# First hand-synchronised version of the whole macaron block: FFN, three-part bf16 causal attention and second FFN, with its five engine programs and its SBUF overlay

A Trainium2 kernel in raw Bass, reviewed for correctness before it was run.

## The reference

~~~python
import numpy as np
import jax
import jax.numpy as jnp
def _softmax(x, axis=-1):
    return jax.nn.softmax(x, axis=axis)
def _gelu(x):
    return jax.nn.gelu(x, approximate=True)
def _silu(x):
    return jax.nn.silu(x)
def _sigmoid(x):
    return jax.nn.sigmoid(x)
def _layernorm(x, axis=-1, eps=1e-05):
    m = jnp.mean(x, axis=axis, keepdims=True)
    v = jnp.var(x, axis=axis, keepdims=True)
    return (x - m) / jnp.sqrt(v + eps)
def _scatter_add(tgt, idx, src, axis=0):
    return tgt.at[idx].add(src)
def _segment_sum(src, seg, n):
    return jax.ops.segment_sum(src, seg, n)
kernel_name = 'mk_macaron_d1_jaxref_r8_21c69f'
def setup_inputs(seed: int=0):
    np.random.seed(seed)
    _w = jnp.asarray
    def _L0_attn_setup():
        import jax, jax.numpy as jnp
        import numpy as np
        HIDDEN = 256
        HEADS = 16
        HEAD_DIM = HIDDEN // HEADS
        key = jax.random.key(seed)
        kx, kq, kk, kv, ko = jax.random.split(key, 5)
        s = 1.0 / np.sqrt(HIDDEN)
        return {'x': jax.random.normal(kx, (2, 256, HIDDEN), dtype=jnp.float32), 'Wq': jax.random.normal(kq, (HIDDEN, HIDDEN), dtype=jnp.float32) * s, 'Wk': jax.random.normal(kk, (HIDDEN, HIDDEN), dtype=jnp.float32) * s, 'Wv': jax.random.normal(kv, (HIDDEN, HIDDEN), dtype=jnp.float32) * s, 'Wo': jax.random.normal(ko, (HIDDEN, HIDDEN), dtype=jnp.float32) * s}
    _L0_attn_in = _L0_attn_setup()
    def _L0_ffn_setup():
        import jax, jax.numpy as jnp
        import numpy as np
        HID = 256
        INTER = 1024
        NEXP = 8
        TOPK = 2
        EPS = 1e-05
        def _mock_fused_moe(x, selected_experts, routing_weights, expert_weight):
            y = jnp.einsum('bsh,hd->bsd', x, expert_weight)
            scale = routing_weights.sum(axis=-1, keepdims=True)
            return y * scale
        key = jax.random.key(seed)
        ks = jax.random.split(key, 6)
        s = lambda fan_in: 1.0 / np.sqrt(fan_in)
        return {'hidden_states': jax.random.normal(ks[0], (4, 512, HID), dtype=jnp.float32), 'gate_w': jax.random.uniform(ks[1], (HID, NEXP), jnp.float32, -s(HID), s(HID)), 'up_w': jax.random.uniform(ks[2], (HID, INTER), jnp.float32, -s(HID), s(HID)), 'down_w': jax.random.uniform(ks[3], (INTER, HID), jnp.float32, -s(INTER), s(INTER)), 'expert_weight': jax.random.normal(ks[4], (HID, HID), dtype=jnp.float32), 'ln_gamma': jnp.ones((HID,), jnp.float32), 'ln_beta': jnp.zeros((HID,), jnp.float32)}
    _L0_ffn_in = _L0_ffn_setup()
    _d = {'L0_attn_x': _L0_attn_in['x'], 'L0_attn_Wq': _L0_attn_in['Wq'], 'L0_attn_Wk': _L0_attn_in['Wk'], 'L0_attn_Wv': _L0_attn_in['Wv'], 'L0_attn_Wo': _L0_attn_in['Wo'], 'L0_ffn_gate_w': _L0_ffn_in['gate_w'], 'L0_ffn_up_w': _L0_ffn_in['up_w'], 'L0_ffn_down_w': _L0_ffn_in['down_w'], 'L0_ffn_expert_weight': _L0_ffn_in['expert_weight'], 'L0_ffn_ln_gamma': _L0_ffn_in['ln_gamma'], 'L0_ffn_ln_beta': _L0_ffn_in['ln_beta']}
    _x0 = _d['L0_attn_x']
    _d['L0_attn_x'] = jax.random.normal(jax.random.fold_in(jax.random.key(seed), 1), (1, 2048, 256), dtype=_x0.dtype)
    del _x0
    return _d
def reference(L0_attn_x, L0_attn_Wq, L0_attn_Wk, L0_attn_Wv, L0_attn_Wo, L0_ffn_gate_w, L0_ffn_up_w, L0_ffn_down_w, L0_ffn_expert_weight, L0_ffn_ln_gamma, L0_ffn_ln_beta):
    def _L0_attn_ref(x, Wq, Wk, Wv, Wo):
        import jax, jax.numpy as jnp
        import numpy as np
        HIDDEN = 256
        HEADS = 16
        HEAD_DIM = HIDDEN // HEADS
        b, s, _ = x.shape
        def split_heads(t):
            return t.reshape(b, s, HEADS, HEAD_DIM).transpose(0, 2, 1, 3)
        Q = split_heads(x @ Wq.T)
        K = split_heads(x @ Wk.T)
        V = split_heads(x @ Wv.T)
        scores = jnp.einsum('bhqd,bhkd->bhqk', Q, K) / jnp.sqrt(jnp.float32(HEAD_DIM))
        causal = jnp.tril(jnp.ones((s, s), dtype=bool))
        scores = jnp.where(causal, scores, jnp.float32(-jnp.inf))
        attn = jax.nn.softmax(scores, axis=-1)
        out = jnp.einsum('bhqk,bhkd->bhqd', attn, V)
        out = out.transpose(0, 2, 1, 3).reshape(b, s, HIDDEN)
        return out @ Wo.T
    def _L0_ffn_ref(hidden_states, gate_w, up_w, down_w, expert_weight, ln_gamma, ln_beta):
        import jax, jax.numpy as jnp
        import numpy as np
        HID = 256
        INTER = 1024
        NEXP = 8
        TOPK = 2
        EPS = 1e-05
        def _mock_fused_moe(x, selected_experts, routing_weights, expert_weight):
            y = jnp.einsum('bsh,hd->bsd', x, expert_weight)
            scale = routing_weights.sum(axis=-1, keepdims=True)
            return y * scale
        residuals = hidden_states
        logits = jnp.einsum('bsh,he->bse', hidden_states, gate_w)
        routing_weights, selected_experts = jax.lax.top_k(logits, TOPK)
        h = jnp.einsum('bsh,hi->bsi', residuals, up_w)
        h = jnp.square(jax.nn.relu(h))
        shared_out = jnp.einsum('bsi,ih->bsh', h, down_w)
        moe_out = _mock_fused_moe(hidden_states, selected_experts, routing_weights, expert_weight)
        y = shared_out + moe_out
        mu = y.mean(axis=-1, keepdims=True)
        var = jnp.mean(jnp.square(y - mu), axis=-1, keepdims=True)
        return (y - mu) * jax.lax.rsqrt(var + EPS) * ln_gamma + ln_beta
    x = L0_attn_x
    x = x + 0.5 * _L0_ffn_ref(_layernorm(x, axis=-1), L0_ffn_gate_w, L0_ffn_up_w, L0_ffn_down_w, L0_ffn_expert_weight, L0_ffn_ln_gamma, L0_ffn_ln_beta)
    x = x + _L0_attn_ref(_layernorm(x, axis=-1), L0_attn_Wq, L0_attn_Wk, L0_attn_Wv, L0_attn_Wo)
    x = x + 0.5 * _L0_ffn_ref(_layernorm(x, axis=-1), L0_ffn_gate_w, L0_ffn_up_w, L0_ffn_down_w, L0_ffn_expert_weight, L0_ffn_ln_gamma, L0_ffn_ln_beta)
    return x
_drawn_inputs = setup_inputs
def setup_inputs(seed=0):
    import zlib
    import numpy as np
    out = dict(_drawn_inputs(seed))
    spreads = {'L0_ffn_ln_gamma': (1.0, 0.2), 'L0_ffn_ln_beta': (0.0, 0.1)}
    factors = {}
    for name, (base, spread) in spreads.items():
        noise = np.random.default_rng([zlib.crc32(name.encode()), seed]).standard_normal(out[name].shape)
        drawn = base * np.exp(spread * noise) if base else spread * noise
        out[name] = jnp.asarray(drawn.astype(out[name].dtype))
    for name, factor in factors.items():
        out[name] = (out[name] * factor).astype(out[name].dtype)
    return out
~~~

## The kernel

A first version; none has passed the check yet.

The kernel computes half-step FFN, causal attention and half-step FFN for 2048 tokens in one launch, with every semaphore placed by hand. FFN products use hi/lo float32r splits. Q and K are split into three bf16 parts, staged through DRAM and stacked on 96 contraction rows, with three more rows that subtract the row maximum. The phases share SBUF by overlaying Q, K, V and the softmax scratch on FFN and projection buffers that are already dead, and a precomputed `PLAN` fixes the order of attention work on each engine.

~~~python
from contextlib import ExitStack
import concourse.bass as bass
from concourse import mybir
F32 = mybir.dt.float32
F32R = mybir.dt.float32r
BF16 = mybir.dt.bfloat16
ALU = mybir.AluOpType
ACT = mybir.ActivationFunctionType
AX = mybir.AxisListType
P = 128
S = 2048
D = 256
I = 1024
E = 8
H = 16
DH = D // H
KC = D // P
IC = I // P
CH = 512
NC = S // CH
TC = CH // P
NT = S // P
G = 4
NG = H // G
YW = D + E
PARTS = 6 * DH
NSH = 3
EPS = 1e-5
LOWEST = -3.0e38
SCALE = float(DH) ** -0.5
KB = 1024
UNITS = [(c, g) for c in range(NC) for g in range(NG)]
NU = len(UNITS)
STEPS = [(u, kt) for u, (c, g) in enumerate(UNITS) for kt in range(TC * c + TC)]
FIRST = [sum(TC * c + TC for c, _ in UNITS[:u]) for u in range(NU + 1)]
PIECES = [(u, i, ch, pair) for u, (c, g) in enumerate(UNITS) for i in range(TC) for ch in range(c + 1) for pair in range(2)]
LEAD = 4
def attention_plan():
    plan, done = [], [0]
    later = {}
    def at(step, *event):
        later.setdefault(min(step, len(STEPS) + 99), []).append(event)
    def pieces(until):
        while done[0] < min(until, len(PIECES)):
            u = PIECES[done[0]][0]
            plan.append(("max", done[0]))
            done[0] += 1
            for w in list(turning):
                turning[w] -= 1
                if not turning[w]:
                    plan.append(("turn", w))
                    del turning[w]
                    sending[w] = 5
            if done[0] == len(PIECES) or PIECES[done[0]][0] != u:
                plan.append(("top", u))
                turning[u] = 2
    turning, sending = {}, {}
    def tick(force=False):
        for w in list(turning):
            if done[0] == len(PIECES):
                plan.append(("turn", w))
                del turning[w]
                sending[w] = 5
        for w in list(sending):
            sending[w] -= 1
            if not sending[w] or force:
                plan.append(("rows", w))
                del sending[w]
    for u, (c, g) in enumerate(UNITS):
        at(FIRST[u + 1] + 3, "inv", u)
        at(FIRST[u + 1] + 6, "norm", u)
        if g == NG - 1:
            at(FIRST[u + 1] + 7, "proj", (c, 0))
            at(FIRST[u + 1] + 7, "proj", (c, 1))
    pieces(2 * (FIRST[1] + LEAD))
    tick(True)
    for s, (u, kt) in enumerate(STEPS):
        n = FIRST[u + 1] - FIRST[u]
        n_next = FIRST[u + 2] - FIRST[u + 1] if u + 2 <= NU else 0
        base = 2 * (FIRST[u + 1] + LEAD)
        k = s - FIRST[u]
        aim = [base + (2 * n_next * (4 * k + x)) // (4 * n) for x in (2, 4)]
        plan.append(("exp", (s, 0)))
        tick()
        plan.append(("exp", (s, 1)))
        tick()
        pieces(aim[0])
        plan.append(("exp", (s, 2)))
        tick()
        if s:
            plan.append(("pv", s - 1))
        plan.append(("exp", (s, 3)))
        tick()
        if s and STEPS[s - 1][0] != u:
            plan.append(("acc", u - 1))
        pieces(aim[1])
        plan.extend(later.pop(s, []))
    plan.append(("pv", len(STEPS) - 1))
    plan.append(("acc", NU - 1))
    for s in sorted(later):
        plan.extend(later[s])
    return plan
PLAN = attention_plan()
def slots_of(plan):
    uses = [e for e in plan if e[0] in ("max", "turn", "proj")]
    return {e: z for z, e in enumerate(uses)}
SLOT = slots_of(PLAN)
PROJECTED = [SLOT[("proj", (c, 1))] + 1 for c in range(NC)]
LAST_PIECE = [max(n for n, p in enumerate(PIECES) if p[0] == u) for u in range(NU)]
def build(nc, x_in, wqT, wkT, wvT, woT, gate_w, up_w, down_w, expert_w, gamma, beta, out):
    def at(name, kb, shape, dt):
        return nc.alloc_sbuf_tensor_at(name, shape, dt, offset=16512 + int(kb * KB))
    with ExitStack() as ctx:
        def sem(name):
            return ctx.enter_context(nc.semaphore(name))
        ident = at("ident", 0, [P, P], F32)
        mask = at("mask", 0.5, [P, P], F32)
        wo = at("wo", 1, [P, NG, D], F32)
        gam = at("gam", 5, [P, D], F32)
        bet = at("bet", 6, [P, D], F32)
        small = 7 * KB
        def tiny(name, shape, dt=F32):
            nonlocal small
            size = 4 if dt == F32 else 2
            for k in shape[1:]:
                size *= k
            t = at(name, small / KB, shape, dt)
            small += -(-size // 32) * 32
            return t
        eps_t = tiny("eps_t", [P, 1])
        stat = tiny("stat", [P, TC, 6])
        mv = tiny("mv", [P, TC, 2])
        sd = tiny("sd", [P, TC])
        rs = tiny("rs", [P, TC])
        stat2 = tiny("stat2", [P, 6])
        mv2 = tiny("mv2", [P, 2, 2])
        sd2 = tiny("sd2", [P, 2])
        rs2 = tiny("rs2", [P, 2])
        top8 = tiny("top8", [P, 8])
        route = tiny("route", [P, 2])
        assert small <= 8 * KB
        WU, WD, WG = KC * I, IC * D, KC * YW
        wall = at("wall", 8, [P, 2 * (WU + WD + WG)], F32R)
        wu = [wall[:, k * WU:(k + 1) * WU].rearrange("p (c n) -> p c n", c=KC) for k in range(2)]
        o = 2 * WU
        wd = [wall[:, o + k * WD:o + (k + 1) * WD].rearrange("p (c n) -> p c n", c=IC) for k in range(2)]
        o += 2 * WD
        wg = [wall[:, o + k * WG:o + (k + 1) * WG].rearrange("p (c n) -> p c n", c=KC) for k in range(2)]
        x = at("x", 45, [P, NT, D], F32)
        xn = at("xn", 61, [P, 2, TC, D], F32)
        xT = [[at(f"xT{b}{k}", 69 + 8 * b + 4 * k, [P, KC, CH], F32R) for k in range(2)] for b in range(2)]
        hT = [at(f"hT{k}", 85 + 16 * k, [P, IC, CH], F32R) for k in range(2)]
        relu = at("relu", 117, [P, 2, CH], F32)
        sq = at("sq", 121, [P, 2, CH], F32)
        moe = at("moe", 125, [P, 2, D], F32)
        y = at("y", 127, [P, 2, D], F32)
        yh = at("yh", 129, [P, 2, D], F32)
        raw_u = at("raw_u", 133, [P, KC, I], F32)
        raw_d = at("raw_d", 141, [P, IC, D], F32)
        raw_g = at("raw_g", 149, [P, KC, YW], F32)
        wp = [[at(f"wp{m}{k}", 154 + 4 * m + 2 * k, [P, KC, D], F32R) for k in range(2)] for m in range(3)]
        xq = at("xq", 166, [P, 2, TC, D], F32)
        xqn = at("xqn", 174, [P, TC, D], F32)
        xqT = [[at(f"xqT{b}{k}", 178 + 8 * b + 4 * k, [P, KC, CH], F32R) for k in range(2)] for b in range(2)]
        parts = at("parts", 194, [P, 2, 3, CH], BF16)
        rest = at("rest", 200, [P, 2, CH], F32)
        Q = at("Q", 8, [P, NC, H, CH], BF16)
        K = at("K", 72, [P, H, S], BF16)
        V = at("V", 136, [P, NT, H, DH + 1], F32)
        pr = at("pr", 154, [P, 3, G, CH], F32)
        att = at("att", 178, [P, NG, CH], F32)
        rb = at("rb", 186, [P, 2, CH], F32)
        x1t = at("x1t", 190, [P, TC, D], F32)
        mxp = at("mxp", 194, [P, 3, NC + 1, G, TC], F32)
        mcol = at("mcol", 195, [P, 2, G * TC], F32)
        mrow = at("mrow", 195.25, [G * TC, 2, NSH, P], BF16)
        mrest = at("mrest", 196.75, [G * TC, 2, P], F32)
        ones = at("ones", 197.75, [NSH, S], BF16)
        den = at("den", 201.75, [32, 2, 64], F32)
        inv = at("inv", 202.25, [32, 2, 64], F32)
        raw_w = at("raw_w", 194, [P, 3, KC, D], F32)
        ps = ctx.enter_context(nc.psum_tensor("ps", [P, 8, CH], F32))
        wall_d = nc.dram_tensor("wall_d", (P, 2 * (WU + WD + WG)), F32).ap()
        x1_d = nc.dram_tensor("x1_d", (S, D), F32).ap()
        x2_d = nc.dram_tensor("x2_d", (S, D), F32).ap()
        part_d = nc.dram_tensor("part_d", (2, 3, D, S), BF16).ap()
        den_d = nc.dram_tensor("den_d", (NU, G * CH), F32).ap()
        inv_d = nc.dram_tensor("inv_d", (NU, G * CH), F32).ap()
        def rows(ap, c):
            return ap[c * CH:(c + 1) * CH, :].rearrange("(t p) d -> p t d", p=P)
        x_loaded = [[sem(f"x_loaded{f}{c}") for c in range(NC)] for f in range(2)]
        wu_loaded, wd_loaded, wg_loaded, wp_loaded, wo_loaded, gb_loaded = (sem(n) for n in ("wu_loaded", "wd_loaded", "wg_loaded", "wp_loaded", "wo_loaded", "gb_loaded"))
        consts_ready = sem("consts_ready")
        w_hi, w_lo = sem("w_hi"), sem("w_lo")
        wall_stored, wall_back = sem("wall_stored"), sem("wall_back")
        gb_ready = sem("gb_ready")
        eps_ready = sem("eps_ready")
        dve = sem("dve")
        pool = sem("pool")
        mv_ready, sd_ready, xn_ready = sem("mv_ready"), sem("sd_ready"), sem("xn_ready")
        turned, xT_hi, xT_lo = sem("turned"), sem("xT_hi"), sem("xT_lo")
        up_done, relu_done, sq_done, hi_done, lo_done = (sem(n) for n in ("up_done", "relu_done", "sq_done", "hi_done", "lo_done"))
        moe_done, y_done = sem("moe_done"), sem("y_done")
        route_ready, moe_scaled, y_summed = sem("route_ready"), sem("moe_scaled"), sem("y_summed")
        mv2_ready, sd2_ready, yh_ready, x_done = (sem(n) for n in ("mv2_ready", "sd2_ready", "yh_ready", "x_done"))
        x1_stored = [sem(f"x1_stored{c}") for c in range(NC)]
        x2_stored = [sem(f"x2_stored{c}") for c in range(NC)]
        out_stored = sem("out_stored")
        xq_loaded = [sem(f"xq_loaded{c}") for c in range(NC)]
        pj_done, part_h, rest_done, part_m, part_l = (sem(n) for n in ("pj_done", "part_h", "rest_done", "part_m", "part_l"))
        vj_done, v_done, v_ones = sem("vj_done"), sem("v_done"), sem("v_ones")
        parts_stored = [sem(f"parts_stored{k}") for k in range(2)]
        qk_loaded = [sem(f"qk_loaded{c}") for c in range(NC)]
        ones_ready, ones_loaded = sem("ones_ready"), sem("ones_loaded")
        at_start = sem("at_start")
        slot_full, slot_free = sem("slot_full"), sem("slot_free")
        top_ready, mrow_ready = sem("top_ready"), sem("mrow_ready")
        m_loaded = [sem(f"m_loaded{k}") for k in range(2)]
        qk_done, exp_done, sel_done, pv_done, acc_out = (sem(n) for n in ("qk_done", "exp_done", "sel_done", "pv_done", "acc_out"))
        den_stored, den_loaded, inv_ready, inv_stored, rb_loaded, norm_done = (sem(n) for n in ("den_stored", "den_loaded", "inv_ready", "inv_stored", "rb_loaded", "norm_done"))
        x1t_loaded = sem("x1t_loaded")
        NF = NC
        FT = NC * TC
        TURN0 = 0
        def turn_no(phase, c):
            return phase * NC + c
        def diag_before(s):
            return sum(1 for u, kt in STEPS[:s] if kt >= TC * UNITS[u][0])
        DIAG = [diag_before(s) for s in range(len(STEPS) + 1)]
        block = ctx.enter_context(nc.Block())
        @block.sync
        def _(sp):
            sp.dma_start(x[:, 0:TC, :], rows(x_in, 0)).then_inc(x_loaded[0][0], 16)
            sp.dma_start(raw_u[:], up_w.rearrange("(c p) n -> p c n", p=P)).then_inc(wu_loaded, 16)
            sp.dma_start(raw_g[:, :, 0:D], expert_w.rearrange("(c p) n -> p c n", p=P)).then_inc(wg_loaded, 16)
            sp.dma_start(raw_g[:, :, D:YW], gate_w.rearrange("(c p) n -> p c n", p=P)).then_inc(wg_loaded, 16)
            sp.dma_start(raw_d[:], down_w.rearrange("(c p) n -> p c n", p=P)).then_inc(wd_loaded, 16)
            sp.dma_start(gam[:], gamma.rearrange("(a d) -> a d", a=1).broadcast_to([P, D])).then_inc(gb_loaded, 16)
            sp.dma_start(bet[:], beta.rearrange("(a d) -> a d", a=1).broadcast_to([P, D])).then_inc(gb_loaded, 16)
            for c in range(1, NC):
                sp.dma_start(x[:, TC * c:TC * c + TC, :], rows(x_in, c)).then_inc(x_loaded[0][c], 16)
            for m, w in enumerate((wqT, wkT, wvT)):
                sp.dma_start(raw_w[:, m], w.rearrange("(c p) n -> p c n", p=P)).then_inc(wp_loaded, 16)
            sp.dma_start(wo[:], woT.rearrange("g p n -> p g n")).then_inc(wo_loaded, 16)
            sp.wait_ge(w_hi, 3)
            sp.wait_ge(w_lo, 3)
            sp.dma_start(wall_d, wall[:].bitcast(F32)).then_inc(wall_stored, 16)
            for c in range(NC):
                sp.wait_ge(x_done, TC * (c + 1))
                sp.dma_start(rows(x1_d, c), x[:, TC * c:TC * c + TC, :]).then_inc(x1_stored[c], 16)
                sp.wait_ge(x1_stored[c], 16)
                if c >= 2:
                    sp.wait_ge(xn_ready, turn_no(1, c - 1))
                sp.dma_start(xq[:, c % 2], rows(x1_d, c)).then_inc(xq_loaded[c], 16)
            sp.wait_ge(wall_stored, 16)
            sp.wait_ge(y_summed, FT)
            sp.wait_ge(ones_ready, 1)
            sp.dma_start(K[PARTS:PARTS + NSH], ones[:].rearrange("r (a s) -> r a s", a=1).broadcast_to([NSH, H, S])).then_inc(ones_loaded, 16)
            for c in range(NC):
                for w in range(4):
                    n = 4 * c + w
                    m, hc = w // 2, w % 2
                    sp.wait_ge(part_l, n + 1)
                    sp.dma_start(part_d[m, :, hc * P:(hc + 1) * P, c * CH:(c + 1) * CH].rearrange("a d s -> d a s"),
                                 parts[:, n % 2]).then_inc(parts_stored[n % 2], 16)
                for k in range(2):
                    sp.wait_ge(parts_stored[k], 16 * (2 * c + 2))
                for r in range(6):
                    for m, dst, order in ((0, Q[:, c], (0, 0, 1, 1, 0, 2)), (1, K[:, :, c * CH:(c + 1) * CH], (0, 1, 0, 1, 2, 0))):
                        sp.dma_start(dst[r * DH:(r + 1) * DH],
                                     part_d[m, order[r], :, c * CH:(c + 1) * CH].rearrange("(h d) s -> d h s", d=DH)).then_inc(qk_loaded[c], 16)
            for u, (c, g) in enumerate(UNITS):
                if g == 0:
                    sp.wait_ge(vj_done, NT)
                    if c:
                        sp.wait_ge(x2_stored[c - 1], 16)
                    sp.dma_start(x1t[:], rows(x1_d, c)).then_inc(x1t_loaded, 16)
                sp.wait_ge(acc_out, u + 1)
                sp.dma_start(den_d[u].rearrange("(j q) -> j q", j=G), att[DH:P:32, g, :]).then_inc(den_stored, 16)
                sp.wait_ge(den_stored, 16 * (u + 1))
                if u >= 2:
                    sp.wait_ge(inv_ready, u - 1)
                sp.dma_start(den[:, u % 2], den_d[u].rearrange("(p q) -> p q", p=32)).then_inc(den_loaded, 16)
                sp.wait_ge(inv_ready, u + 1)
                sp.dma_start(inv_d[u].rearrange("(p q) -> p q", p=32), inv[:, u % 2]).then_inc(inv_stored, 16)
                sp.wait_ge(inv_stored, 16 * (u + 1))
                if u >= 2:
                    sp.wait_ge(norm_done, u - 1)
                sp.dma_start(rb[:, u % 2], inv_d[u].rearrange("(j a q) -> j a q", j=G, a=1).broadcast_to([G, 32, CH])).then_inc(rb_loaded, 16)
                if u == 12:
                    sp.wait_ge(qk_done, 4 * FIRST[12])
                    sp.dma_start(wall[:].bitcast(F32), wall_d).then_inc(wall_back, 16)
                if g == NG - 1:
                    sp.wait_ge(slot_free, PROJECTED[c])
                    sp.dma_start(rows(x2_d, c), x1t[:]).then_inc(x2_stored[c], 16)
            sp.wait_ge(qk_done, 4 * len(STEPS))
            for c in range(NC):
                sp.wait_ge(x2_stored[c], 16)
                sp.dma_start(x[:, TC * c:TC * c + TC, :], rows(x2_d, c)).then_inc(x_loaded[1][c], 16)
            for c in range(NC):
                sp.wait_ge(x_done, FT + TC * (c + 1))
                sp.dma_start(rows(out, c), x[:, TC * c:TC * c + TC, :]).then_inc(out_stored, 16)
            sp.wait_ge(out_stored, 16 * NC)
        @block.gpsimd
        def _(gp):
            count = [0]
            def link(ins):
                count[0] += 1
                ins.then_inc(pool, 1)
                gp.wait_ge(pool, count[0])
            nc.gpsimd.memset(ident[:], 0.0).then_inc(consts_ready, 1)
            nc.gpsimd.memset(mask[:], 0.0).then_inc(consts_ready, 1)
            gp.wait_ge(consts_ready, 2)
            nc.gpsimd.affine_select(out=ident[:], in_=ident[:], compare_op=ALU.not_equal, fill=1.0, base=0,
                                    pattern=[[-1, P]], channel_multiplier=1).then_inc(consts_ready, 1)
            nc.gpsimd.affine_select(out=mask[:], in_=mask[:], compare_op=ALU.is_ge, fill=LOWEST, base=0,
                                    pattern=[[-1, P]], channel_multiplier=1).then_inc(consts_ready, 1)
            def ffn(f):
                for c in range(NC):
                    n = NF * f + c
                    for i in range(IC):
                        u = IC * n + i
                        gp.wait_ge(relu_done, u + 1)
                        if u >= 2:
                            gp.wait_ge(lo_done, u - 1)
                        nc.gpsimd.tensor_tensor(sq[:, u % 2], relu[:, u % 2], relu[:, u % 2], ALU.mult).then_inc(sq_done, 1)
                    for j in range(TC):
                        v = TC * n + j
                        gp.wait_ge(gb_ready, 2)
                        gp.wait_ge(yh_ready, v + 1)
                        link(nc.gpsimd.tensor_tensor(yh[:, v % 2], yh[:, v % 2], gam[:], ALU.mult))
                        link(nc.gpsimd.tensor_tensor(yh[:, v % 2], yh[:, v % 2], bet[:], ALU.add))
                        xt = x[:, TC * c + j]
                        nc.gpsimd.tensor_tensor(xt, xt, yh[:, v % 2], ALU.add).then_inc(x_done, 1)
            ffn(0)
            gp.wait_ge(y_done, FT)
            gp.wait_ge(w_lo, 3)
            gp.wait_ge(w_hi, 3)
            nc.gpsimd.memset(V[:, :, :, DH:DH + 1], 1.0).then_inc(v_ones, 1)
            for kind, what in PLAN:
                if kind == "exp" and what[1] == G - 1:
                    s = what[0]
                    u, kt = STEPS[s]
                    c = UNITS[u][0]
                    if kt >= TC * c:
                        q0 = P * (kt - TC * c)
                        gp.wait_ge(exp_done, G * (s + 1))
                        blk = pr[:, s % 3, :, q0:q0 + P]
                        nc.gpsimd.affine_select(out=blk, in_=blk, compare_op=ALU.is_ge, fill=0.0, base=0,
                                                pattern=[[0, G], [1, P]], channel_multiplier=-1).then_inc(sel_done, 1)
                elif kind == "norm":
                    g = UNITS[what][1]
                    gp.wait_ge(rb_loaded, 16 * (what + 1))
                    gp.wait_ge(den_stored, 16 * (what + 1))
                    nc.gpsimd.tensor_tensor(att[:, g], att[:, g], rb[:, what % 2], ALU.mult).then_inc(norm_done, 1)
            ffn(1)
        @block.scalar
        def _(act):
            def weight_hi(dst, src, loaded, n):
                act.wait_ge(loaded, n)
                nc.scalar.copy(dst, src).then_inc(w_hi, 1)
            def sqrt_of(c_no):
                act.wait_ge(mv_ready, c_no + 1)
                nc.scalar.activation(sd[:], mv[:, :, 1], ACT.Sqrt, bias=eps_t[:, 0:1]).then_inc(sd_ready, 1)
            def turned_hi(c_no, dst):
                act.wait_ge(turned, c_no + 1)
                nc.scalar.copy(dst, ps[:, 0:KC, :]).then_inc(xT_hi, 1)
            def ffn(f):
                base = turn_no(2 * f, 0)
                sqrt_of(base)
                if f:
                    act.wait_ge(vj_done, NT)
                turned_hi(base, xT[0][0][:])
                for c in range(NC):
                    n = NF * f + c
                    if c + 1 < NC:
                        sqrt_of(base + c + 1)
                    for i in range(IC):
                        u = IC * n + i
                        act.wait_ge(up_done, u + 1)
                        if u >= 2:
                            act.wait_ge(sq_done, u - 1)
                        nc.scalar.activation(relu[:, u % 2], ps[:, 2 + u % 2, :], ACT.Relu).then_inc(relu_done, 1)
                        act.wait_ge(relu_done, u + 1)
                        if n and i == 0:
                            act.wait_ge(y_done, TC * n)
                        nc.scalar.activation(hT[0][:, i], relu[:, u % 2], ACT.Square).then_inc(hi_done, 1)
                    if c + 1 < NC:
                        if n >= 1:
                            act.wait_ge(y_done, TC * n)
                        turned_hi(base + c + 1, xT[(c + 1) % 2][0][:])
                    for j in range(TC):
                        v = TC * n + j
                        act.wait_ge(route_ready, v + 1)
                        if v >= 2:
                            act.wait_ge(y_summed, v - 1)
                        nc.scalar.mul(moe[:, v % 2], ps[:, 6 + v % 2, 0:D], route[:, v % 2:v % 2 + 1]).then_inc(moe_scaled, 1)
                        act.wait_ge(mv2_ready, v + 1)
                        nc.scalar.activation(sd2[:, v % 2:v % 2 + 1], mv2[:, v % 2, 1:2], ACT.Sqrt, bias=eps_t[:, 0:1]).then_inc(sd2_ready, 1)
            act.wait_ge(eps_ready, 1)
            weight_hi(wu[0], raw_u[:], wu_loaded, 16)
            weight_hi(wd[0], raw_d[:], wd_loaded, 16)
            weight_hi(wg[0], raw_g[:], wg_loaded, 32)
            for m in range(3):
                weight_hi(wp[m][0][:], raw_w[:, m], wp_loaded, 48)
            ffn(0)
            for c in range(NC):
                sqrt_of(turn_no(1, c))
                if c >= 2:
                    act.wait_ge(vj_done, TC * (c - 1))
                turned_hi(turn_no(1, c), xqT[c % 2][0][:])
                for w in range(4):
                    n = 4 * c + w
                    act.wait_ge(pj_done, n + 1)
                    if n >= 2:
                        act.wait_ge(parts_stored[n % 2], 16 * (n // 2))
                    if n == 0:
                        act.wait_ge(w_lo, 6)
                    nc.scalar.copy(parts[:, n % 2, 0], ps[:, 2 + n % 2, :]).then_inc(part_h, 1)
                    act.wait_ge(rest_done, n + 1)
                    nc.scalar.copy(parts[:, n % 2, 1], rest[:, n % 2]).then_inc(part_m, 1)
                for j in range(TC):
                    t = TC * c + j
                    act.wait_ge(vj_done, t + 1)
                    if t == 0:
                        act.wait_ge(v_ones, 1)
                    nc.scalar.copy(V[:, t, :, 0:DH], ps[:, 4 + t % 2, 0:D].rearrange("p (h d) -> p h d", h=H)).then_inc(v_done, 1)
            act.wait_ge(parts_stored[0], 16 * 2 * NC)
            act.wait_ge(parts_stored[1], 16 * 2 * NC)
            act.wait_ge(vj_done, NT)
            for kind, what in PLAN:
                if kind == "exp":
                    s, j = what
                    e = G * s + j
                    u, kt = STEPS[s]
                    c = UNITS[u][0]
                    q0 = max(0, P * (kt - TC * c))
                    act.wait_ge(qk_done, e + 1)
                    if s >= 3 and j == 0:
                        act.wait_ge(pv_done, s - 2)
                    nc.scalar.activation(pr[:, s % 3, j, q0:CH], ps[:, e % 3, q0:CH], ACT.Exp, scale=SCALE).then_inc(exp_done, 1)
                elif kind == "acc":
                    c, g = UNITS[what]
                    act.wait_ge(pv_done, FIRST[what + 1])
                    if c:
                        act.wait_ge(slot_full, PROJECTED[c - 1])
                    nc.scalar.copy(att[:, g], ps[:, 3, :]).then_inc(acc_out, 1)
                elif kind == "rows":
                    c, g = UNITS[what]
                    act.wait_ge(mrow_ready, what + 1)
                    if what == 0:
                        for k in range(1):
                            act.wait_ge(y_summed, FT)
                            act.wait_ge(wall_stored, 16)
                    for a in range(NSH):
                        act.dma_start(Q[PARTS + a:PARTS + a + 1, c, G * g:G * g + G, :].rearrange("o j (i q) -> o (j i) q", q=P),
                                      mrow[:, what % 2, a, :]).then_inc(m_loaded[what % 2], 16)
            ffn(1)
        @block.vector
        def _(v_):
            count = [0]
            def link(ins):
                count[0] += 1
                ins.then_inc(dve, 1)
                v_.wait_ge(dve, count[0])
            def weight_lo(dst, src, hi, n):
                v_.wait_ge(w_hi, n)
                nc.vector.tensor_tensor(dst, src, hi.bitcast(F32), ALU.subtract).then_inc(w_lo, 1)
            def layer_norm(c_no, src, dst, free_at):
                for j in range(TC):
                    last = nc.vector.bn_stats(stat[:, j], src[:, j])
                link(last)
                for j in range(TC):
                    last = nc.vector.bn_aggr(mv[:, j], stat[:, j])
                last.then_inc(mv_ready, 1)
                v_.wait_ge(sd_ready, c_no + 1)
                link(nc.vector.reciprocal(rs[:], sd[:]))
                if free_at:
                    v_.wait_ge(turned, free_at)
                for j in range(TC):
                    last = nc.vector.tensor_scalar(dst[:, j], src[:, j], mv[:, j, 0:1], rs[:, j:j + 1], ALU.subtract, ALU.mult)
                last.then_inc(xn_ready, 1)
            def turned_lo(c_no, dst, hi):
                v_.wait_ge(xT_hi, c_no + 1)
                nc.vector.tensor_tensor(dst, ps[:, 0:KC, :], hi.bitcast(F32), ALU.subtract).then_inc(xT_lo, 1)
            def ffn(f):
                base = turn_no(2 * f, 0)
                if f:
                    v_.wait_ge(qk_done, G * len(STEPS))
                    v_.wait_ge(pv_done, len(STEPS))
                    v_.wait_ge(norm_done, NU)
                v_.wait_ge(x_loaded[f][0], 16)
                layer_norm(base, x[:, 0:TC], xn[:, 0], 0)
                turned_lo(base, xT[0][1][:], xT[0][0][:])
                for c in range(NC):
                    n = NF * f + c
                    if c + 1 < NC:
                        v_.wait_ge(x_loaded[f][c + 1], 16)
                        layer_norm(base + c + 1, x[:, TC * (c + 1):TC * (c + 2)], xn[:, (c + 1) % 2], base + c if c else 0)
                    for i in range(IC):
                        u = IC * n + i
                        v_.wait_ge(hi_done, u + 1)
                        v_.wait_ge(sq_done, u + 1)
                        nc.vector.tensor_tensor(hT[1][:, i], sq[:, u % 2], hT[0][:, i].bitcast(F32), ALU.subtract).then_inc(lo_done, 1)
                    if c + 1 < NC:
                        turned_lo(base + c + 1, xT[(c + 1) % 2][1][:], xT[(c + 1) % 2][0][:])
                    def normalised(v):
                        k = v % 2
                        v_.wait_ge(sd2_ready, v + 1)
                        link(nc.vector.reciprocal(rs2[:, k:k + 1], sd2[:, k:k + 1]))
                        if v >= 2:
                            v_.wait_ge(x_done, v - 1)
                        nc.vector.tensor_scalar(yh[:, k], y[:, k], mv2[:, k, 0:1], rs2[:, k:k + 1], ALU.subtract, ALU.mult).then_inc(yh_ready, 1)
                    for j in range(TC):
                        v = TC * n + j
                        k = v % 2
                        v_.wait_ge(moe_done, v + 1)
                        link(nc.vector.max(top8[:], ps[:, 6 + k, D:YW]))
                        nc.vector.tensor_tensor(route[:, k:k + 1], top8[:, 0:1], top8[:, 1:2], ALU.add).then_inc(route_ready, 1)
                        if j:
                            normalised(v - 1)
                        v_.wait_ge(moe_scaled, v + 1)
                        v_.wait_ge(y_done, v + 1)
                        nc.vector.tensor_tensor(y[:, k], ps[:, 4 + k, 0:D], moe[:, k], ALU.add).then_inc(y_summed, 1)
                        v_.wait_ge(y_summed, v + 1)
                        link(nc.vector.bn_stats(stat2[:], y[:, k]))
                        nc.vector.bn_aggr(mv2[:, k], stat2[:]).then_inc(mv2_ready, 1)
                    normalised(TC * n + TC - 1)
            nc.vector.memset(eps_t[:], EPS).then_inc(eps_ready, 1)
            v_.wait_ge(wu_loaded, 16)
            weight_lo(wu[1], raw_u[:], wu[0], 1)
            weight_lo(wd[1], raw_d[:], wd[0], 2)
            weight_lo(wg[1], raw_g[:], wg[0], 3)
            for m in range(3):
                weight_lo(wp[m][1][:], raw_w[:, m], wp[m][0][:], 4 + m)
            v_.wait_ge(gb_loaded, 32)
            nc.vector.tensor_scalar(gam[:], gam[:], 0.5, None, ALU.mult).then_inc(gb_ready, 1)
            nc.vector.tensor_scalar(bet[:], bet[:], 0.5, None, ALU.mult).then_inc(gb_ready, 1)
            ffn(0)
            for c in range(NC):
                v_.wait_ge(xq_loaded[c], 16)
                layer_norm(turn_no(1, c), xq[:, c % 2], xqn[:], turn_no(1, c) if c else 0)
                turned_lo(turn_no(1, c), xqT[c % 2][1][:], xqT[c % 2][0][:])
                def low_part(n):
                    v_.wait_ge(part_m, n + 1)
                    nc.vector.tensor_tensor(parts[:, n % 2, 2], rest[:, n % 2], parts[:, n % 2, 1], ALU.subtract).then_inc(part_l, 1)
                for w in range(4):
                    n = 4 * c + w
                    v_.wait_ge(part_h, n + 1)
                    nc.vector.tensor_tensor(rest[:, n % 2], ps[:, 2 + n % 2, :], parts[:, n % 2, 0], ALU.subtract).then_inc(rest_done, 1)
                    if w:
                        low_part(n - 1)
                low_part(4 * c + 3)
            v_.wait_ge(parts_stored[0], 16 * 2 * NC)
            v_.wait_ge(parts_stored[1], 16 * 2 * NC)
            v_.wait_ge(part_l, 4 * NC)
            nc.vector.memset(ones[:], 1.0).then_inc(ones_ready, 1)
            nc.vector.memset(mxp[:], LOWEST).then_inc(at_start, 1)
            nc.vector.memset(ps[:, 3, :], 0.0).then_inc(at_start, 1)
            v_.wait_ge(at_start, 1)
            v_.wait_ge(consts_ready, 4)
            for event in PLAN:
                kind, what = event
                if kind == "max":
                    z = SLOT[event]
                    slot = ps[:, 4 + 2 * (z % 2):6 + 2 * (z % 2), :]
                    u, i, ch, pair = PIECES[what]
                    c = UNITS[u][0]
                    mx = mxp[:, u % 3]
                    v_.wait_ge(slot_full, z + 1)
                    if (i, ch, pair) == (0, 0, 0) and u >= 3:
                        v_.wait_ge(top_ready, u - 2)
                    off = CH if ch < c else P * i
                    if off:
                        last = nc.vector.tensor_reduce(mx[:, ch + 1, 2 * pair:2 * pair + 2, i], slot[:, :, 0:off], AX.X, ALU.max)
                    if ch == c:
                        for k in range(2):
                            blk = slot[:, k, P * i:P * i + P]
                            last = nc.vector.tensor_tensor_reduce(blk, blk, mask[:], 1.0, LOWEST, ALU.add, ALU.max,
                                                                  mx[:, 0, 2 * pair + k, i:i + 1])
                    last.then_inc(slot_free, 1)
                elif kind == "top":
                    c = UNITS[what][0]
                    v_.wait_ge(slot_free, SLOT[("max", LAST_PIECE[what])] + 1)
                    nc.vector.tensor_reduce(mcol[:, what % 2], mxp[:, what % 3, 0:c + 2].rearrange("p s j i -> p (j i) s"), AX.X,
                                            ALU.max).then_inc(top_ready, 1)
                elif kind == "turn":
                    z = SLOT[event]
                    b = what % 2
                    src = ps[0:G * TC, 4 + 2 * (z % 2), 0:P]
                    v_.wait_ge(slot_full, z + 1)
                    if what >= 2:
                        v_.wait_ge(m_loaded[b], 16 * NSH * (what // 2))
                    link(nc.vector.tensor_scalar(mrow[:, b, 0], src, -1.0, None, ALU.mult))
                    nc.vector.scalar_tensor_tensor(out=mrest[:, b], in0=src, scalar=-1.0, in1=mrow[:, b, 0],
                                                   op0=ALU.mult, op1=ALU.subtract).then_inc(slot_free, 1)
                    v_.wait_ge(slot_free, z + 1)
                    link(nc.vector.tensor_copy(mrow[:, b, 1], mrest[:, b]))
                    nc.vector.tensor_tensor(mrow[:, b, 2], mrest[:, b], mrow[:, b, 1], ALU.subtract).then_inc(mrow_ready, 1)
                elif kind == "inv":
                    v_.wait_ge(den_loaded, 16 * (what + 1))
                    if what >= 2:
                        v_.wait_ge(inv_stored, 16 * (what - 1))
                    nc.vector.reciprocal(inv[:, what % 2], den[:, what % 2]).then_inc(inv_ready, 1)
                elif kind == "proj":
                    c, half = what
                    z = SLOT[event]
                    v_.wait_ge(slot_full, z + 1)
                    v_.wait_ge(x1t_loaded, 16 * (c + 1))
                    xt = x1t[:, 2 * half:2 * half + 2, :]
                    nc.vector.tensor_tensor(xt, ps[:, 4 + 2 * (z % 2):6 + 2 * (z % 2), 0:D], xt, ALU.add).then_inc(slot_free, 1)
            ffn(1)
        @block.tensor
        def _(pe):
            def turn(c_no, src, free):
                pe.wait_ge(xn_ready, c_no + 1)
                if c_no:
                    pe.wait_ge(xT_hi, c_no)
                    pe.wait_ge(xT_lo, c_no)
                for j in range(TC):
                    for k in range(KC):
                        mm = nc.tensor.transpose(ps[:, k, P * j:P * j + P], src[:, j, P * k:P * k + P], ident[:])
                mm.then_inc(turned, 1)
            def product(dst, lhs, rhs, chunks):
                n = 0
                for k in chunks:
                    for a, b in ((0, 0), (0, 1), (1, 0)):
                        mm = nc.tensor.matmul(dst, lhs(a, k), rhs(b, k), start=(n == 0), stop=(n == 3 * len(chunks) - 1))
                        n += 1
                return mm
            def ffn(f):
                base = turn_no(2 * f, 0)
                if f:
                    pe.wait_ge(slot_free, PROJECTED[NC - 1])
                    pe.wait_ge(wall_back, 16)
                turn(base, xn[:, 0], 0)
                pe.wait_ge(w_hi, 1)
                pe.wait_ge(w_lo, 1)
                for c in range(NC):
                    n = NF * f + c
                    xt = xT[c % 2]
                    pe.wait_ge(xT_hi, base + c + 1)
                    pe.wait_ge(xT_lo, base + c + 1)
                    for i in range(IC):
                        u = IC * n + i
                        if u >= 2:
                            pe.wait_ge(relu_done, u - 1)
                        product(ps[:, 2 + u % 2, :], lambda a, k: wu[a][:, k, P * i:P * i + P], lambda b, k: xt[b][:, k, :],
                                range(KC)).then_inc(up_done, 1)
                    if c + 1 < NC:
                        turn(base + c + 1, xn[:, (c + 1) % 2], 0)
                    if n == 0:
                        pe.wait_ge(w_hi, 3)
                        pe.wait_ge(w_lo, 3)
                    for j in range(TC):
                        v = TC * n + j
                        if v >= 2:
                            pe.wait_ge(moe_scaled, v - 1)
                            pe.wait_ge(y_summed, v - 1)
                            pe.wait_ge(route_ready, v - 1)
                        product(ps[:, 6 + v % 2, 0:YW], lambda a, k: xt[a][:, k, P * j:P * j + P], lambda b, k: wg[b][:, k, :],
                                range(KC)).then_inc(moe_done, 1)
                        for i in range(IC):
                            if j == 0:
                                pe.wait_ge(lo_done, IC * n + i + 1)
                            for m, (a, b) in enumerate(((0, 0), (0, 1), (1, 0))):
                                mm = nc.tensor.matmul(ps[:, 4 + v % 2, 0:D], hT[a][:, i, P * j:P * j + P], wd[b][:, i, :],
                                                      start=(i == 0 and m == 0), stop=(i == IC - 1 and m == 2))
                        mm.then_inc(y_done, 1)
            pe.wait_ge(consts_ready, 4)
            ffn(0)
            pe.wait_ge(w_hi, 6)
            pe.wait_ge(w_lo, 6)
            for c in range(NC):
                c_no = turn_no(1, c)
                turn(c_no, xqn, 0)
                if c == 0:
                    pe.wait_ge(relu_done, IC * NF)
                    pe.wait_ge(y_summed, FT)
                pe.wait_ge(xT_hi, c_no + 1)
                pe.wait_ge(xT_lo, c_no + 1)
                xt = xqT[c % 2]
                for w in range(4):
                    n = 4 * c + w
                    m, hc = w // 2, w % 2
                    if n >= 2:
                        pe.wait_ge(rest_done, n - 1)
                    product(ps[:, 2 + n % 2, :], lambda a, k: wp[m][a][:, k, P * hc:P * hc + P], lambda b, k: xt[b][:, k, :],
                            range(KC)).then_inc(pj_done, 1)
                for j in range(TC):
                    t = TC * c + j
                    if t >= 2:
                        pe.wait_ge(v_done, t - 1)
                    product(ps[:, 4 + t % 2, 0:D], lambda a, k: xt[a][:, k, P * j:P * j + P], lambda b, k: wp[2][b][:, k, :],
                            range(KC)).then_inc(vj_done, 1)
            pe.wait_ge(v_done, NT)
            pe.wait_ge(part_l, 4 * NC)
            pe.wait_ge(at_start, 2)
            pe.wait_ge(ones_loaded, 16)
            pe.wait_ge(wo_loaded, 16)
            for event in PLAN:
                kind, what = event
                if kind == "max":
                    z = SLOT[event]
                    u, i, ch, pair = PIECES[what]
                    c, g = UNITS[u]
                    if z >= 2:
                        pe.wait_ge(slot_free, z - 1)
                    if (g, i, ch, pair) == (0, 0, 0, 0):
                        pe.wait_ge(qk_loaded[c], 16 * 12)
                    w = CH if ch < c else P * (i + 1)
                    for k in range(2):
                        h = G * g + 2 * pair + k
                        mm = nc.tensor.matmul(ps[:, 4 + 2 * (z % 2) + k, 0:w], Q[0:PARTS, c, h, P * i:P * i + P],
                                              K[0:PARTS, h, CH * ch:CH * ch + w], start=True, stop=True)
                    mm.then_inc(slot_full, 1)
                elif kind == "turn":
                    z = SLOT[event]
                    pe.wait_ge(slot_free, z - 1)
                    pe.wait_ge(top_ready, what + 1)
                    nc.tensor.transpose(ps[0:G * TC, 4 + 2 * (z % 2), 0:P], mcol[:, what % 2], ident[:]).then_inc(slot_full, 1)
                elif kind == "exp":
                    s, j = what
                    e = G * s + j
                    u, kt = STEPS[s]
                    c, g = UNITS[u]
                    if e >= 3:
                        pe.wait_ge(exp_done, e - 2)
                    if kt == 0 and j == 0:
                        pe.wait_ge(m_loaded[u % 2], 16 * NSH * (u // 2 + 1))
                    q0 = max(0, P * (kt - TC * c))
                    h = G * g + j
                    nc.tensor.matmul(ps[:, e % 3, q0:CH], K[0:PARTS + NSH, h, P * kt:P * kt + P], Q[0:PARTS + NSH, c, h, q0:CH],
                                     start=True, stop=True).then_inc(qk_done, 1)
                elif kind == "pv":
                    s = what
                    u, kt = STEPS[s]
                    c, g = UNITS[u]
                    q0 = max(0, P * (kt - TC * c))
                    pe.wait_ge(exp_done, G * (s + 1))
                    if kt >= TC * c:
                        pe.wait_ge(sel_done, DIAG[s + 1])
                    if kt == 0 and u:
                        pe.wait_ge(acc_out, u)
                    for j in range(G):
                        mm = nc.tensor.matmul(ps[32 * j:32 * j + DH + 1, 3, q0:CH], V[:, kt, G * g + j, :], pr[:, s % 3, j, q0:CH],
                                              start=(kt == 0), stop=(kt == TC * c + TC - 1))
                    mm.then_inc(pv_done, 1)
                elif kind == "proj":
                    c, half = what
                    z = SLOT[event]
                    pe.wait_ge(slot_free, z - 1)
                    pe.wait_ge(norm_done, NG * (c + 1))
                    for k in range(2):
                        t = 2 * half + k
                        for g in range(NG):
                            mm = nc.tensor.matmul(ps[:, 4 + 2 * (z % 2) + k, 0:D], att[:, g, P * t:P * t + P], wo[:, g, :],
                                                  start=(g == 0), stop=(g == NG - 1))
                    mm.then_inc(slot_full, 1)
            ffn(1)
def kernel(L0_attn_x, L0_attn_Wq, L0_attn_Wk, L0_attn_Wv, L0_attn_Wo, L0_ffn_gate_w, L0_ffn_up_w, L0_ffn_down_w,
           L0_ffn_expert_weight, L0_ffn_ln_gamma, L0_ffn_ln_beta):
    import numpy as np
    import concourse.bacc as bacc
    from concourse.bass_utils import run_bass_kernel_spmd
    wo = np.asarray(L0_attn_Wo)
    woT = np.zeros((NG, G, 32, D), wo.dtype)
    woT[:, :, :DH, :] = wo.T.reshape(NG, G, DH, D)
    arrays = {
        "x": np.asarray(L0_attn_x).reshape(S, D),
        "wqT": np.ascontiguousarray(np.asarray(L0_attn_Wq).T),
        "wkT": np.ascontiguousarray(np.asarray(L0_attn_Wk).T),
        "wvT": np.ascontiguousarray(np.asarray(L0_attn_Wv).T),
        "woT": woT.reshape(NG, P, D),
        "gate_w": np.ascontiguousarray(L0_ffn_gate_w),
        "up_w": np.ascontiguousarray(L0_ffn_up_w),
        "down_w": np.ascontiguousarray(L0_ffn_down_w),
        "expert_w": np.ascontiguousarray(L0_ffn_expert_weight),
        "gamma": np.ascontiguousarray(L0_ffn_ln_gamma),
        "beta": np.ascontiguousarray(L0_ffn_ln_beta),
    }
    nc = bacc.Bacc("TRN2", target_bir_lowering=False, num_devices=1)
    args = [nc.dram_tensor(f"in_{n}", a.shape, mybir.dt.from_np(a.dtype), kind="ExternalInput").ap() for n, a in arrays.items()]
    res = nc.dram_tensor("res", (S, D), F32, kind="ExternalOutput").ap()
    build(nc, *args, res)
    r = run_bass_kernel_spmd(nc, [{f"in_{n}": a for n, a in arrays.items()}], core_ids=[0])
    return r.results[0]["res"].reshape(1, S, D)
~~~

## The check

The check is the build for the chip, then a run in the instruction-level simulator with its race detector on. The run must end, and the outputs must be finite and agree with the reference within bounds. The ways it can end:

A. it passes
B. a data race: two accesses to the same memory (SBUF, PSUM or DRAM) that nothing orders, a PSUM bank conflict among them
C. a semaphore race: a wait that different increments can meet, or an increment or clear that is not ordered with a wait and can change what the wait sees
D. deadlock or hang: instructions wait on each other for ever, whether the build finds the cycle, the simulator stops, or the run times out
E. NaN or inf turns up in an output or on the way
F. wrong values: finite, but they differ from the reference by more than the check allows
G. a read of memory that was never written or still holds another tile's data, or an access out of bounds
H. the build refuses the kernel: no space, an operand or instruction that the hardware rules do not allow, or a check of the builder such as low-precision accumulation
I. the chip stops the program with an error

## The review, before the run

**SBUF map.** The highest end is `rest`, 200 + 4 KiB, so 16512 + 208896 = 225408 bytes, which is inside 224 KiB. Among the overlays that matter are `raw_w` under `parts`, Q over `wall`/`x`/`xn`, K over `hT` to `yh`, V over `raw_*`, and `ones` (197.75 to 201.75) over `parts` (194 to 200) and `rest`.

**First FFN, checked and found ordered.**
- Banks 0-1: `turn` waits `xT_hi` and `xT_lo` at `c_no`. DVE reads only after ACT, through `xT_hi`.
- Banks 2-3: PE waits `relu_done, u - 1`. Banks 4-7: PE waits `moe_scaled`, `y_summed` and `route_ready` at `v - 1`.
- `hT` is rewritten only after `y_done, TC * n`. The `xT` slot has the same guard in ACT before `turned_hi`.
- `sq`, `relu`, `moe`, `yh`, `mv2` and `sd2` each have a two-back wait or a transitive one.
- Same-engine read-after-write goes through `link`, the engine's own wait on the increment it made (`relu_done`, `y_summed`), or a round trip through another engine.
- Load semaphores with several DMAs (`wg_loaded`, `gb_loaded`, `wp_loaded`) are waited only at their full count.

**Projection phase, the doubtful place.** The order of the sync engine's own program matters here, because it alone issues both the `xq` reloads and the `parts` stores.

First cycle:
- The sync loop at `c = 3` runs `sp.wait_ge(xn_ready, turn_no(1, c - 1))`, which is `xn_ready >= 6`.
- FFN 0 gives 4 and projection chunk 0 gives 5. The sixth comes from DVE's `layer_norm` for chunk 1, after all of chunk 0's `rest`/`low_part` work.
- In chunk 0, ACT at `n = 2` runs `act.wait_ge(parts_stored[n % 2], 16 * (n // 2))`, so it needs `parts_stored[0] >= 16`.
- That increment comes only from the sync engine's store of `n = 0`, which stands after the `xq` loop.
- DVE waits `part_h >= 3`, ACT waits for the store, and the sync engine waits for DVE. Nothing can move.

Second cycle, independent of the first:
- The sync engine runs `sp.wait_ge(ones_ready, 1)` before the loop that stores `parts`.
- The only increment of `ones_ready` is DVE's `memset(ones[:], 1.0)`, placed after `v_.wait_ge(parts_stored[0], 16 * 2 * NC)`, that is 128.
- DVE's wait is right for the overlay, since `ones` lies on `parts`. But all 16 stores come after the sync engine's wait, so the count is 0 when it stops.
- Repairing the `xq` wait alone would therefore still leave the program stuck.

No other queue issues those stores, and no other instruction increments `ones_ready`. Neither cycle depends on timing.

**Later phases, read as if reached.**
- `PLAN` consumes every piece. Slot `c + 1`, `i = 0` of `mxp` keeps its `LOWEST` seed, because earlier units write only lower slots.
- Rows 17-31 of each quadrant of bank 3 are zeroed before `acc` reads them. `start` on `kt == 0` clears per quadrant, which agrees with the Trainium skill's PSUM page, where groups in different quadrants of one bank are independent.
- The masks have the right sign. The part orders (0,0,1,1,0,2) and (0,1,0,1,2,0) give the six leading products. Masked exponents stay finite before `affine_select`.
- `rb_loaded` is one counter for two slots. For units 0-2 nothing orders `rb` load `u + 1` after the wait on load `u`. The Trainium skill's DMA page warns of this pattern. It is a real weakness, but it lies behind the stall.

**Build.** Two DMAs pair views of different shape with equal element counts: `rb` [128,512] with [4,32,512], and the `Q` row [1,16,128] with [16,128]. `wall` is also reloaded as plain float32 and then read as float32r. Either could be refused. Nothing in the code settles it.

The least trusted place is the sync program from the `xq` loop through `sp.wait_ge(ones_ready, 1)`.

A 1%, B 3%, C 2%, D 86%, E 1%, F 1%, G 1%, H 4%, I 1%

Forecast: D

## The result

The version deadlocked.

~~~text
DeadlockException: Deadlock detected!
simulate(): machine quiescent with 54 timeline(s) still parked — deadlock:
  core 0 I-1328: parked on SemWait { wait: SyncWait { sync_type: semaphore, id: 164, ant_name: Some("parts_stored0"), wait_mode: sem_ge_imm, wait_value: Some(16), wait_reg: None }, receive_overhead_ns: 8 }
  core 0 I-1330: parked on DeviceAcquire { device: Engine { engine: Activation, component: WAIT_STAGE }, role: OTHER, parts: DeviceParts { mask: 65535, mode: 0 } }
  core 0 I-1332: parked on DeviceAcquire { device: Engine { engine: Activation, component: WAIT_STAGE }, role: OTHER, parts: DeviceParts { mask: 65535, mode: 0 } }
  core 0 I-148: parked on SemWait { wait: SyncWait { sync_type: semaphore, id: 125, ant_name: Some("xn_ready"), wait_mode: sem_ge_imm, wait_value: Some(6), wait_reg: None }, receive_overhead_ns: 0 }
  core 0 I-3730: parked on SemWait { wait: SyncWait { sync_type: semaphore, id: 157, ant_name: Some("part_h"), wait_mode: sem_ge_imm, wait_value: Some(3), wait_reg: None }, receive_overhead_ns: 7 }
  core 0 I-3732: parked on DeviceAcquire { device: Engine { engine: DVE, component: WAIT_STAGE }, role: OTHER, parts: DeviceParts { mask: 65535, mode: 0 } }
  core 0 I-3734: parked on DeviceAcquire { device: Engine { engine: DVE, component: WAIT_STAGE }, role: OTHER, parts: DeviceParts { mask: 65535, mode: 0 } }
  core 0 I-3736: parked on DeviceAcquire { device: Engine { engine: DVE, component: WAIT_STAGE }, role: OTHER, parts: DeviceParts { mask: 65535, mode: 0 } }
  core 0 I-3738: parked on DeviceAcquire { device: Engine { engine: DVE, component: WAIT_STAGE }, role: OTHER, parts: DeviceParts { mask: 65535, mode: 0 } }
  core 0 I-3740: parked on DeviceAcquire { device: Engine { engine: DVE, component: WAIT_STAGE }, role: OTHER, parts: DeviceParts { mask: 65535, mode: 0 } }
  core 0 I-3741: parked on DeviceAcquire { device: Engine { engine: DVE, component: WAIT_STAGE }, role: OTHER, parts: DeviceParts { mask: 65535, mode: 0 } }
  core 0 I-3742: parked on DeviceAcquire { device: Engine { engine: DVE, component: WAIT_STAGE }, role: OTHER, parts: DeviceParts { mask: 65535, mode: 0 } }
  core 0 I-3743: parked on DeviceAcquire { device: Engine { engine: DVE, component: WAIT_STAGE }, role: OTHER, parts: DeviceParts { mask: 65535, mode: 0 } }
  core 0 I-3748: parked on DeviceAcquire { device: Engine { engine: DVE, component: ISSUE_QUEUE }, role: OTHER, parts: DeviceParts { mask: 65535, mode: 0 } }
  core 0 I-6298: parked on DeviceAcquire { device: Engine { engine: PE,
~~~

## The repair

A later version passed the same check. Against the failing version:

~~~diff
--- before.py
+++ after.py
@@ -217,7 +217,8 @@
         top_ready, mrow_ready = sem("top_ready"), sem("mrow_ready")
         m_loaded = [sem(f"m_loaded{k}") for k in range(2)]
         qk_done, exp_done, sel_done, pv_done, acc_out = (sem(n) for n in ("qk_done", "exp_done", "sel_done", "pv_done", "acc_out"))
-        den_stored, den_loaded, inv_ready, inv_stored, rb_loaded, norm_done = (sem(n) for n in ("den_stored", "den_loaded", "inv_ready", "inv_stored", "rb_loaded", "norm_done"))
+        den_stored, den_loaded, inv_ready, inv_stored, norm_done = (sem(n) for n in ("den_stored", "den_loaded", "inv_ready", "inv_stored", "norm_done"))
+        rb_loaded = [sem(f"rb_loaded{k}") for k in range(2)]
         x1t_loaded = sem("x1t_loaded")
         NF = NC
         FT = NC * TC
@@ -249,14 +250,14 @@
                 sp.wait_ge(x_done, TC * (c + 1))
                 sp.dma_start(rows(x1_d, c), x[:, TC * c:TC * c + TC, :]).then_inc(x1_stored[c], 16)
                 sp.wait_ge(x1_stored[c], 16)
-                if c >= 2:
-                    sp.wait_ge(xn_ready, turn_no(1, c - 1))
-                sp.dma_start(xq[:, c % 2], rows(x1_d, c)).then_inc(xq_loaded[c], 16)
+                if c < 2:
+                    sp.dma_start(xq[:, c % 2], rows(x1_d, c)).then_inc(xq_loaded[c], 16)
             sp.wait_ge(wall_stored, 16)
             sp.wait_ge(y_summed, FT)
-            sp.wait_ge(ones_ready, 1)
-            sp.dma_start(K[PARTS:PARTS + NSH], ones[:].rearrange("r (a s) -> r a s", a=1).broadcast_to([NSH, H, S])).then_inc(ones_loaded, 16)
             for c in range(NC):
+                if c + 2 < NC:
+                    sp.wait_ge(xn_ready, turn_no(1, c) + 1)
+                    sp.dma_start(xq[:, c % 2], rows(x1_d, c + 2)).then_inc(xq_loaded[c + 2], 16)
                 for w in range(4):
                     n = 4 * c + w
                     m, hc = w // 2, w % 2
@@ -269,6 +270,8 @@
                     for m, dst, order in ((0, Q[:, c], (0, 0, 1, 1, 0, 2)), (1, K[:, :, c * CH:(c + 1) * CH], (0, 1, 0, 1, 2, 0))):
                         sp.dma_start(dst[r * DH:(r + 1) * DH],
                                      part_d[m, order[r], :, c * CH:(c + 1) * CH].rearrange("(h d) s -> d h s", d=DH)).then_inc(qk_loaded[c], 16)
+            sp.wait_ge(ones_ready, 1)
+            sp.dma_start(K[PARTS:PARTS + NSH], ones[:].rearrange("r (a s) -> r a s", a=1).broadcast_to([NSH, H, S])).then_inc(ones_loaded, 16)
             for u, (c, g) in enumerate(UNITS):
                 if g == 0:
                     sp.wait_ge(vj_done, NT)
@@ -286,7 +289,7 @@
                 sp.wait_ge(inv_stored, 16 * (u + 1))
                 if u >= 2:
                     sp.wait_ge(norm_done, u - 1)
-                sp.dma_start(rb[:, u % 2], inv_d[u].rearrange("(j a q) -> j a q", j=G, a=1).broadcast_to([G, 32, CH])).then_inc(rb_loaded, 16)
+                sp.dma_start(rb[:, u % 2], inv_d[u].rearrange("(j a q) -> j a q", j=G, a=1).broadcast_to([G, 32, CH])).then_inc(rb_loaded[u % 2], 16)
                 if u == 12:
                     sp.wait_ge(qk_done, 4 * FIRST[12])
                     sp.dma_start(wall[:].bitcast(F32), wall_d).then_inc(wall_back, 16)
@@ -350,7 +353,7 @@
                                                 pattern=[[0, G], [1, P]], channel_multiplier=-1).then_inc(sel_done, 1)
                 elif kind == "norm":
                     g = UNITS[what][1]
-                    gp.wait_ge(rb_loaded, 16 * (what + 1))
+                    gp.wait_ge(rb_loaded[what % 2], 16 * (what // 2 + 1))
                     gp.wait_ge(den_stored, 16 * (what + 1))
                     nc.gpsimd.tensor_tensor(att[:, g], att[:, g], rb[:, what % 2], ALU.mult).then_inc(norm_done, 1)
             ffn(1)
~~~

## Which parts matter

Each of these was run through the same check:

- only the part of the repair at lines 252 to 260 (from `if c >= 2:`) of the failing version: deadlocked, as before
- only the part of the repair at lines 272 to 272 (from `for u, (c, g) in enumerate(UNITS):`) of the failing version: deadlocked, as before
- the repair without its part at lines 252 to 260 (from `if c >= 2:`) of the failing version: deadlocked, as before
- the repair without its part at lines 272 to 272 (from `for u, (c, g) in enumerate(UNITS):`) of the failing version: deadlocked, as before

## Why

The sync engine issues both the `xq` reloads and the `parts` stores, and its program puts them in an order that the other engines cannot meet.

**The cycle that stopped the run.** In the sync program the `xq` loop comes first, with `sp.wait_ge(xn_ready, turn_no(1, c - 1))`. The loop that stores `parts` and increments `parts_stored` stands after it.

- At `c = 2` the wait is for 4 + 1 = 5. FFN 0 gives 4 and projection chunk 0 gives the fifth, so it passes.
- At `c = 3` the wait is for 4 + 2 = 6, the value in the tool's `xn_ready` line.
- The sixth increment is in DVE's `layer_norm` for chunk 1, which stands after chunk 0's `rest`/`low_part` work. DVE reaches `n = 2` there and waits `part_h >= 3`.
- That `part_h` is on ACT's copy for `n = 2`, which stands behind `act.wait_ge(parts_stored[n % 2], 16 * (n // 2))`, that is `parts_stored0 >= 16`.
- Only the sync engine's store of `n = 0` gives that, and it stands after the wait for 6.

So sync waits for DVE, DVE for ACT, and ACT for sync. The printed semaphore waits are these three: `parts_stored0` 16, `xn_ready` 6 and `part_h` 3. PE's `turn` for chunk 1 also waits for 6, but PE does not get that far. Its third V product waits `v_done >= 1`, which ACT gives only after chunk 0's eight copies into `parts`.

**A second cycle behind the first.** `sp.wait_ge(ones_ready, 1)` stands before the store loop. DVE's `memset(ones[:], 1.0)` stands after its waits for 16 * 2 * 4 = 128 on each `parts_stored`. Those counts need all 16 stores, so this wait could never be met either. The failing run stopped before reaching it.

**The repair.** The part at lines 252 to 260 does two things. It loads only the first two `xq` chunks early and issues chunk `c + 2` inside the store loop, after `turn_no(1, c) + 1`. The normalisation that frees the slot needs none of the stores that follow, so the first cycle is gone. It also removes the early `ones_ready` wait and its DMA into K. The part at line 272 puts those two lines back after the stores. Together the two parts remove the causes and leave the data protection in place.

**What the runs of parts decide.** Both parts are needed. With line 272 alone, or with everything except 252 to 260, the old `xq` wait remains. With 252 to 260 alone, or with everything except 272, no DMA increments `ones_loaded`, so `pe.wait_ge(ones_loaded, 16)` can never pass. Those two deadlocks therefore do not prove the second cycle, which rests on reading the code. Keeping the early `ones_ready` wait while repairing only `xq` was not run.

Splitting `rb_loaded` into one semaphore per slot has nothing to do with this deadlock. It removes a shared count between the loads of the two slots. Whether the check passes without it was not run. The parked lists of the part runs are not printed.

## On a chip

A chip would hang as well, because the cycle is in the program's own waits and increments and no timing can break it. The Trainium skill's page on debugging hangs lists an unsatisfiable set of semaphore waits as a cause of kernel hangs. No chip run is shown.

## The review in hindsight

The review was right. The deciding step was to evaluate the wait at the last trip of the sync loop, `xn_ready >= 6`, to find that the sixth increment lies in chunk 1's `layer_norm`, and then to follow DVE and ACT back to the `n = 0` store later in the sync program. The three values it named, 6, 3 and 16, are the ones the tool printed.

It went on past the first cycle and found the `ones_ready` wait. The repair moved that wait, although no run isolates it. Its remark on the shared `rb_loaded` counter also matches a change in the repair. The limit holds up for units 0-2: with eight or more steps in the next unit, a later `affine_select` stands behind the previous norm in GpSimd's order and `pv` waits for it, while a four-step unit ends before that.

The build doubts did not come true: the program built and ran to the deadlock.

## What to carry to other kernels

When one engine issues several streams of DMAs, write its program as one list. For each wait, check that no increment it needs depends, through other engines, on an entry further down that list. Evaluate prefetch waits at the last trip, since here `c = 2` passed and only `c = 3` could not. After finding one cycle keep reading, because a second one can lie behind it, and when moving a wait make sure that the DMA it guarded is still issued.
